# A change to a kernel

A Trainium2 kernel in raw Bass. Each change is traced through the code before it is run; then its result is given, and at the end why.

## The inputs

From the reference program:

~~~python
kernel_name = 'mk_adj_ffn_d2_adj_r2_a0d0bd'
~~~

The reference program's inputs, by name, type and shape:

~~~text
x: float32 [5000, 128]
adj: float32 [5000, 5000]
L0_gnn_h0: float32 [5000, 128]
L0_gnn_y: float32 [5000, 16]
L0_ffn_Wr: float32 [128, 8]
L0_ffn_W1s: float32 [128, 512]
L0_ffn_b1s: float32 [512]
L0_ffn_W2s: float32 [512, 128]
L0_ffn_b2s: float32 [128]
L0_ffn_W1p: float32 [8, 128, 512]
L0_ffn_b1p: float32 [8, 512]
L0_ffn_W2p: float32 [8, 512, 128]
L0_ffn_b2p: float32 [8, 128]
L1_gnn_weight: float32 [257, 128]
L1_gnn_bias: float32 [128]
L1_ffn_gate_w: float32 [128, 8]
L1_ffn_gate_b: float32 [8]
L1_ffn_W1: float32 [8, 128, 256]
L1_ffn_b1: float32 [8, 256]
L1_ffn_W2: float32 [8, 256, 128]
L1_ffn_b2: float32 [8, 128]
~~~

## The kernel

This version passes the check below. Parts that the changes do not touch are left out, as marked.

~~~python
from contextlib import ExitStack
import numpy as np
import concourse.bass as bass
from concourse import mybir
ALU = mybir.AluOpType
ACT = mybir.ActivationFunctionType
F32 = mybir.dt.float32
F32R = mybir.dt.float32r
BF16 = mybir.dt.bfloat16
U32 = mybir.dt.uint32
AX = mybir.AxisListType
N = 5000
P = 128
D = 128
CW = 512
CH = -(-N // CW)
NB = CH * CW // P
TB = CW // P
CLS = 16
E = 8
# ... lines 21 to 32 left out
A_STEPS = {"aggregate": 0, "residual": 9, "stats": 10, "var": 11, "power": 12, "norm": 13, "turn": 16,
           "copy": 17, "router": 19, "logits": 20, "exp": (21, 22, 23, 24), "top": (26, 27, 28),
           "turn_mask": 30, "copy_mask": 31, "write_mask": 32, "spread": 2, "high": 38, "low": 40}
TILE = CW
REGION = (CH + 1) * CW
# ... lines 38 to 47 stand in the diff
A_FIRST = {"top": (33, 35, 37), "turn_mask": 39, "copy_mask": 41, "write_mask": 41, "exp": (22, 23, 24, 25)}
Z_FIRST = {}
Z_LAST = {}
class Layer:
    def __init__(self, name, shared, per_expert, down_lag, steps, first, last):
# ... lines 53 to 59 left out
        self.steps, self.first, self.last = steps, {**steps, **first}, {**steps, **last}
# ... lines 61 to 68 left out
        same = [x for x in range(e) if self.down_bank(x) == self.down_bank(e)]
        if same:
            return chunk * self.experts + same[-1] + 1
        same = [x for x in range(self.experts) if self.down_bank(x) == self.down_bank(e)]
        return (chunk - 1) * self.experts + same[-1] + 1
def kernel_body(nc, x_t, adj_in, adj_out, h0_t, y_t, wr0, w1s, b1_0, w2s, b2_0,
                                  w1p, w2p, wg, wg_bias, gate_w, gate_b, w1_1, b1_1, w2_1, b2_1, out):
    ctx = ExitStack()
    place = {}
    def sb(name, shape, dt=F32):
        t = ctx.enter_context(nc.sbuf_tensor(name, shape, dt))
        place[name] = nc.sbuf_base - int(np.prod(shape[1:])) * mybir.dt.size(dt)
        return t
    def over(name, shape, old):
        return nc.alloc_sbuf_tensor_at(name, shape, F32R, offset=place[old])
    def psum(name):
        return ctx.enter_context(nc.psum_tensor(name, [P, CW], F32))
    def sem(name):
        return ctx.enter_context(nc.semaphore(name))
    LA, LZ = Layer("a", 1, 4, 2, A_STEPS, A_FIRST, {}), Layer("b", 0, 2, 4, Z_STEPS, Z_FIRST, Z_LAST)
    xres = sb("xres", [P, NB, D])
# ... lines 90 to 99 left out
    ring = sb("ring", [P, 5, LB * CW])
# ... lines 101 to 108 left out
    absum = sb("absum", [P, CW])
    aggf = sb("aggf", [P, CW])
    xnc = sb("xnc", [P, TB, D])
# ... lines 112 to 146 left out
    red2 = sb("red2", [P, TB])
    maskt = sb("maskt", [E, CW])
    WZ = LZ.hidden * P
# ... lines 150 to 153 left out
    def xnl(b):
        return xnl_chunk(b // TB)[:, b % TB * D:(b % TB + 1) * D]
    adj_over_w2 = over("adj_over_w2", [P, 2, 4, CW], "w2")
    adj_over_m = nc.alloc_sbuf_tensor_at("adj_over_m", [P, 2, CW], F32R, offset=place["m"] + 2 * CW * 4)
    def adj_part(low, b):
# ... lines 159 to 168 stand in the diff
    def late_sb(name, shape, dt=F32, home="mabs"):
        t = nc.alloc_sbuf_tensor_at(name, shape, dt, offset=place[home] + spare[home])
        spare[home] += -(-int(np.prod(shape[1:])) * mybir.dt.size(dt) // 32) * 32
        assert spare[home] <= {"mabs": 2 * CW * 4, "absum": CW * 4}[home]
        return t
    upper = late_sb("upper", [P, P], BF16)
    every = late_sb("every", [P, P], BF16)
    oh = late_sb("oh", [P, TB, E], BF16)
    e1 = late_sb("e1", [P, TB])
    e2 = late_sb("e2", [P, TB])
    pos = late_sb("pos", [P, TB, E])
# ... lines 180 to 186 stand in the diff
    over_limit = late_sb("over_limit", [P, E, CH])
    ntile = late_sb("ntile", [P, E])
    cum = late_sb("cum", [P, E])
    shift = late_sb("shift", [P, E])
    passed = late_sb("passed", [P, TILES, E])
    shifted = late_sb("shifted", [P, TILES, E])
# ... lines 193 to 200 stand in the diff
    dbank = [psum("d0"), psum("d1")]
    misc = psum("misc")
# ... lines 203 to 209 stand in the diff
    x_landed = [sem(f"x_landed{i}") for i in range(4)]
    weights_landed = sem("weights_landed")
    up_landed = sem("up_landed")
# ... lines 213 to 225 left out
    xn_last_landed = sem("xn_last_landed")
    xn_high = sem("xn_high")
    xn_low, xn_low_odd = sem("xn_low"), sem("xn_low_odd")
# ... lines 229 to 246 stand in the diff
    aux_landed = sem("aux_landed")
    weights2_landed = sem("weights2_landed")
    graph_weights_landed = sem("graph_weights_landed")
# ... lines 250 to 275 left out
    def wait(eng, s, value):
        if isinstance(value, int) and value <= 0:
            return
        eng.wait_ge(s, value)
# ... lines 280 to 283 left out
    def blks(chunk):
        return bass.ds(chunk * TB, TB)
    def pipeline(eng, iteration, to=CH + 3):
# ... lines 287 to 304 left out
    def add_abs(eng, k, b):
        wait(eng, abs_made, k * NB + b + 1)
        wait(eng, abs_added, k * (NB - 1) + b - 1)
        eng.tensor_tensor(absum[:], mabs[:, b % 2, :], absum[:], ALU.add).then_inc(abs_added, 1)
# ... lines 309 to 323 left out
        return 16 * (DEFER * LOADS // 4 + (k - DEFER) * (LOADS // 2) + l // 2 + 1)
    def y_in(j, c):
        at = (2 * j + c) * CW
# ... lines 327 to 336 stand in the diff
        return part.bitcast(F32) if what == "down" else part
    def tile_bias(t, what, hb=0):
        at = 6 * D + {"up": hb, "down": 2}[what]
        return wb[:, t % WB_BUFS, at:at + 1].bitcast(F32)
    def up_weights(e):
        raw = ffn[:] if e < LA.shared else maskb[:, e - LA.shared, :]
        return raw, slice(e * LA.per_expert * P, (e + 1) * LA.per_expert * P)
# ... lines 344 to 348 left out
    def _(sp):
        def load_x(i):
            sp.dma_start(xres[:, i * 10:(i + 1) * 10, :], x_t[:, i * 10:(i + 1) * 10, :]).then_inc(x_landed[i], 16)
# ... lines 352 to 435 left out
        sp.dma_start(wgs, wg[0:2 * D, :].rearrange("(g d) o -> d g o", g=2)).then_inc(graph_weights_landed, 16)
        sp.dma_start(wedge, wg[2 * D:2 * D + 1, :].to_broadcast([P, D])).then_inc(graph_weights_landed, 16)
        sp.dma_start(wbias, wg_bias.to_broadcast([P, D])).then_inc(graph_weights_landed, 16)
# ... lines 439 to 441 left out
                         ).then_inc(ring2_landed[l % 5], 16)
        for l in range(5, LOADS):
            z_load(0, l)
# ... lines 445 to 451 stand in the diff
            row = sp.value_load(base_u[0:1, e:e + 1], min_val=0, max_val=(e + 1) * REGION - 2 * TILE)
            sp.dma_start(rows_dram[bass.ds(row, 2 * TILE), :].rearrange("(p q) d -> p q d", p=P), null_rows[:]
                         ).then_inc(rows_filled, 16)
        sp.dma_start(rows_dram[NULL_TILE:, :].rearrange("(p q) d -> p q d", p=P), null_rows[:, 0:TILE // P, :]
                     ).then_inc(rows_filled, 16)
        sp.wait_ge(table_made, 1)
# ... lines 458 to 466 stand in the diff
            e = sp.value_load(table[0:1, 1, t:t + 1], min_val=0, max_val=E - 1)
# ... lines 468 to 479 stand in the diff
            for t in range(TB):
                last = pe.transpose(misc[:, t * P:(t + 1) * P], src(t), ident[:])
            last.then_inc(done, 1)
# ... lines 483 to 490 left out
        def down(L, S, j, hb):
            e, part = divmod(hb, L.per_expert)
            d, at, first, last = dbank[L.down_bank(e)], slice(hb * D, (hb + 1) * D), part == 0, part == L.per_expert - 1
# ... lines 494 to 496 left out
            pe.matmul(d[:], w2[:, hb, :], h[:, hb % H_BUFS, :], start=first, stop=last).then_inc(S["down_made"], 1)
# ... lines 498 to 502 left out
        def turn_mask(L, S, j):
            wait(pe, S["mask_made"], j + 1)
            for t in range(TB):
                last = pe.transpose(misc[0:E, t * P:(t + 1) * P], mask[:, t, :], ident[:])
# ... lines 507 to 513 stand in the diff
            flat = oh[:].rearrange("p t e -> p (t e)")
            pe.matmul(misc[:, 0:TB * E], upper[:], flat, start=True, stop=False, skip_group_check=True)
            for d in range(1, TB):
                pe.matmul(misc[:, d * E:TB * E], every[:], flat[:, 0:(TB - d) * E], start=False, stop=False,
                          skip_group_check=True)
            for t in range(TB):
                last = pe.matmul(misc[:, TB * E:(TB + 1) * E], every[:], oh[:, t, :], start=False, stop=t == TB - 1,
                                 skip_group_check=True)
            last.then_inc(rank_made, 1)
        def router(L, S, j, which):
            wait(pe, S["xnf_made"], j + 1)
            for t in range(TB):
                last = pe.matmul(misc[:, t * E:(t + 1) * E], xnf[:, t * P:(t + 1) * P], wr[:, which, :],
                                 start=True, stop=True)
            last.then_inc(S["router_made"], 1)
# ... lines 529 to 535 left out
        def a_iteration(k, agg, mid, run_ffn, end):
            L, S = LA, SA
            for s in range(STEPS):
# ... lines 539 to 546 left out
                if run_ffn:
                    if isinstance(k, int) and k == 2 and s == 0:
                        pe.wait_ge(up_split, LA.experts)
# ... lines 550 to 567 left out
                if mid and s == 1:
# ... lines 569 to 571 left out
                    for t in range(TB):
                        last = pe.matmul(misc[:, t:t + 1], absum[:, t * P:(t + 1) * P], ones[:],
                                         start=True, stop=True)
                    last.then_inc(rowsum_made, 1)
# ... lines 576 to 591 left out
        def z_iteration(k, agg, mid):
            L, S = LZ, SZ
            for s in range(STEPS):
# ... lines 595 to 615 left out
                if mid and s == L.at("product", k):
# ... lines 617 to 621 left out
                    for t in range(TB):
                        pe.matmul(misc[:, t * P:(t + 1) * P], auxf[:, t * P:(t + 1) * P], wgs[:, 0, :],
                                  start=True, stop=False)
                        last = pe.matmul(misc[:, t * P:(t + 1) * P], aggf[:, t * P:(t + 1) * P], wgs[:, 1, :],
                                         start=False, stop=True)
                    last.then_inc(S["agg_turned"], 1)
# ... lines 628 to 634 left out
        def turn_in(t):
            pe.wait_ge(xt_landed[t % XT_BUFS], 16 * (t // XT_BUFS + 1))
            wait(pe, tile_low, t)
            for q in range(TB):
                last = pe.transpose(sbank[0][:, q * P:(q + 1) * P], tile_rows(t)[:, q, :], ident[:])
            last.then_inc(tile_turned, 1)
        def turn_out(t):
            pe.wait_ge(yt_made, t + 1)
            wait(pe, yo_made, t)
            for q in range(TB):
                last = pe.transpose(sbank[1][:, q * P:(q + 1) * P], (ffn, term)[t % 2][:, q * P:(q + 1) * P], ident[:])
            last.then_inc(yt_turned, 1)
        def tile_up_part(t, hb):
            n, u = t * LZ.per_expert + hb, ubank[hb % 2]
            pe.wait_ge(tile_low, t + 1)
            if hb == 0:
                pe.wait_ge(wb_landed[t % WB_BUFS], 16 * (t // WB_BUFS + 1))
# ... lines 652 to 655 left out
        def tile_down_part(t, hb):
# ... lines 657 to 660 left out
            pe.matmul(dbank[t % 2][:], tile_part(t, "down", hb), h[:, n % H_BUFS, :], start=hb == 0,
                      stop=hb == LZ.per_expert - 1).then_inc(tile_down, 1)
# ... lines 663 to 675 left out
    def _(act):
# ... lines 677 to 681 left out
        def y_high_copy(c):
            act.wait_ge(yraw_landed[min(c, 2)], 16 * 4)
            raw, at = y_piece(c)
            act.copy(ysta[:, at], raw).then_inc(y_high, 1)
        def iteration(L, S, k, agg, mid, run_ffn, bias):
            j = k - 1
            for s in range(STEPS):
                if L is LA and isinstance(k, int) and k == 0 and s % Y_BLOCKS == 0 and s // Y_BLOCKS + 1 < Y_PIECES:
                    y_high_copy(s // Y_BLOCKS + 1)
                if L is LA and isinstance(k, int) and k == 1 and 20 <= s < 20 + LA.experts:
                    act.wait_ge(up_landed, 32)
                    raw, at = up_weights(s - 20)
                    act.copy(w1h[:, at], raw).then_inc(up_high, 1)
                    if s == 20:
                        act.wait_ge(small_landed, 16 * 7)
                if L is LZ and agg and s < NB:
                    if isinstance(k, int) and k == 0 and s % TB == 0:
                        c = s // TB
                        act.wait_ge(xn_last_landed if c == CH - 1 else xn_landed, 16)
                        act.copy(xnh[:, c * TB:(c + 1) * TB, :], xn[:, c * TB:(c + 1) * TB, :]).then_inc(xn_high, 1)
# ... lines 702 to 707 left out
                if L is LZ and isinstance(k, int) and k == 0 and s == 5:
                    act.wait_ge(SA["experts_added"], CH * LA.experts)
# ... lines 710 to 713 left out
                if L is LZ and isinstance(k, int) and k == 1 and s == 3:
                    act.wait_ge(up_landed, 48)
                    act.copy(w1h[:, 0:WZ], stage[:, 0:WZ]).then_inc(up_high, 1)
                if L is LZ and isinstance(k, int) and k == 2 and s == 3:
                    act.wait_ge(dispatch_set, 1)
                    act.copy(biases[:, :, 0:2], b1z[:].rearrange("p (e f) -> p e f", e=E))
                    act.copy(biases[:, :, 2:4], b2z[:].unsqueeze(2).to_broadcast([P, E, 2])).then_inc(biases_joined, 1)
                    act.wait_ge(biases_joined, 1)
                    act.wait_ge(up_split, LA.experts + 1)
# ... lines 723 to 728 left out
                if mid and s == L.at("aggregate", k):
                    wait(act, S["agg_blocks"], k * NB)
                    wait(act, S["agg_turned"], j)
                    act.copy(aggf[:], abank[:]).then_inc(S["aggf_made"], 1)
# ... lines 733 to 747 left out
                if mid and L is LA and s == L.at("copy_mask", k):
                    wait(act, S["mask_turned"], j + 1)
                    wait(act, S["mask_written"], 16 * j)
                    act.copy(maskt[:], misc[0:E, :]).then_inc(S["maskt_made"], 1)
                if mid and L is LA and s == L.at("write_mask", k):
                    wait(act, S["maskt_made"], j + 1)
                    act.dma_start(mask_dram[bass.ds(j, 1)].rearrange("o e n -> (o e) n"), maskt[:]
                                  ).then_inc(S["mask_written"], 16)
                if mid and L is LZ and s == L.at("copy_aux", k):
                    wait(act, aux_turned, j + 1)
                    wait(act, S["agg_turned"], j)
                    wait(act, abs_made, CH * NB)
                    act.copy(auxf, misc[:]).then_inc(auxf_made, 1)
                if mid and s == L.at("copy", k):
# ... lines 762 to 770 stand in the diff
                        wait(act, S["up_made"], (k - 1) * L.hidden)
                    act.copy(xnfh[:], xnf[:]).then_inc(S["xnf_high"], 1)
        def spread_mask(L, S, j):
            wait(act, S["mask_written"], 16 * (j + 1))
            wait(act, S["experts_added"], L.experts * j)
            act.wait_ge(up_split, LA.experts)
            act.dma_start(maskb[:].rearrange("p e n -> p (e n)"),
                          mask_dram[bass.ds(j, 1)].rearrange("o e n -> o (e n)")
                          .to_broadcast([P, E * CW])).then_inc(S["maskb_landed"], 16)
        y_high_copy(0)
        pipeline(act, lambda k, agg, mid, run_ffn, end: iteration(LA, SA, k, agg, mid, run_ffn, b1), CH + 2)
        act.wait_ge(SA["down_made"], CH * LA.hidden)
        act.wait_ge(s_made, CH * NB)
        z_pipeline(act, lambda k, agg, mid: iteration(LZ, SZ, k, agg, mid, False, b1z))
        def tile_high_part(t):
            act.wait_ge(tile_turned, t + 1)
            wait(act, tile_up, t * LZ.per_expert)
            act.copy(xnfh[:], sbank[0][:]).then_inc(tile_high, 1)
# ... lines 789 to 794 left out
                act.activation(h[:, n % H_BUFS, :], ubank[hb % 2][:], ACT.Gelu, bias=tile_bias(t, "up", hb)
                               ).then_inc(tile_gelu, 1)
            if t + 1 < TILES:
                tile_high_part(t + 1)
        for j in range(CH):
            act.wait_ge(out_made, j + 1)
            act.dma_start(out[:, j * TB:(j + 1) * TB, :], xres[:, j * TB:(j + 1) * TB, :]).then_inc(out_written, 16)
        act.wait_ge(out_written, 16 * CH)
    @block.vector
    def _(dve):
        def norm_stats(stat_at, src, chain):
            carry(dve, dve_carried)
            for t in range(TB):
                last = dve.bn_stats(stats[:, stat_at + t, :], src(t))
            last.then_inc(chain, 1)
        def norm_var(stat_at, chain, base, var_ready):
            dve.wait_ge(chain, base + 1)
            carry(dve, dve_carried)
            for t in range(TB):
                last = dve.bn_aggr(mv[:, stat_at + t, :], stats[:, stat_at + t, :])
            last.then_inc(chain, 1)
            dve.wait_ge(chain, base + 2)
            dve.tensor_scalar(vareps[:, stat_at:stat_at + TB], mv[:, stat_at:stat_at + TB, 1], LN_EPS, None, ALU.add
                              ).then_inc(var_ready, 1)
        def norm_apply(stat_at, src, dst, rstd_ready, count, done):
            dve.wait_ge(rstd_ready, count)
            for t in range(TB):
                last = dve.tensor_scalar(dst[:, t, :], src(t), mv[:, stat_at + t, 0:1],
                                         rstd[:, stat_at + t:stat_at + t + 1], ALU.subtract, ALU.mult)
            last.then_inc(done, 1)
        def rows_of(j):
            return lambda t: xres[:, bass.ds(j * TB + t, 1), :].rearrange("p o d -> p (o d)")
# ... lines 827 to 830 left out
        def router_logits(S, j, biased):
# ... lines 832 to 834 left out
            if biased:
                dve.tensor_tensor(lg[:], v, gateb[:], ALU.add).then_inc(S["router_chain"], 1)
# ... lines 837 to 839 left out
            dve.tensor_reduce(red2[:], lg[:], AX.X, ALU.max).then_inc(S["router_chain"], 1)
            wait(dve, S["router_chain"], 2 * j + 2)
            dve.tensor_tensor(lg[:], lg[:], spread(red2), ALU.subtract).then_inc(S["lg_made"], 1)
# ... lines 843 to 845 left out
        def top_two(S, j, part, over_all):
            count = [(0, 6, 11)[part]]
            def step(ins):
                count[0] += 1
                ins.then_inc(S["mask_chain"], 1)
                dve.wait_ge(S["mask_chain"], TOP_STEPS * j + count[0])
# ... lines 852 to 857 left out
            if part == 0:
                wait(dve, S["exp_made"], TB * (j + 1))
                if over_all:
                    dve.wait_ge(dispatch_set, 1)
                wait(dve, posn_read if over_all else S["mask_turned"], j)
                one_hot(first, ex, e1 if over_all else red)
                step(dve.scalar_tensor_tensor(ex2[:], first[:], -2.0, ex[:], ALU.mult, ALU.add))
            elif part == 1:
                one_hot(second, ex2, e2 if over_all else red)
            elif over_all:
                dve.tensor_tensor(oh[:], first[:], second[:], ALU.add).then_inc(oh_made, 1)
# ... lines 869 to 876 stand in the diff
                step(dve.tensor_tensor(second[:], second[:], ex[:], ALU.mult))
                step(dve.tensor_reduce(red[:], second[:], AX.X, ALU.add))
                step(dve.reciprocal(red2[:], red[:]))
                assert count[0] == TOP_STEPS
                dve.tensor_tensor(mask[:], second[:], spread(red2), ALU.mult).then_inc(S["mask_made"], 1)
        def place_rows(j):
            def step(ins, at):
                ins.then_inc(place_chain, 1)
                dve.wait_ge(place_chain, 4 * j + at)
            wait(dve, rank_made, j + 1)
            step(dve.tensor_tensor(pos[:], misc[:, 0:TB * E].rearrange("p (t e) -> p t e", t=TB),
                                   base[:].unsqueeze(1).to_broadcast([P, TB, E]), ALU.add), 1)
            if not (isinstance(j, int) and j == CH - 1):
                dve.tensor_tensor(base_u[:], misc[:, TB * E:(TB + 1) * E], base[:], ALU.add).then_inc(base_counted, 1)
            dve.tensor_tensor(base[:], misc[:, TB * E:(TB + 1) * E], base[:], ALU.add).then_inc(posn_read, 1)
            step(dve.tensor_tensor(first[:], pos[:], first[:], ALU.mult), 2)
# ... lines 893 to 898 stand in the diff
            if s == L.at("logits", k):
                router_logits(S, j, biased)
            for part in range(3):
                if s == L.at("top", k)[part]:
                    top_two(S, j, part, biased)
            if L is LA and s == L.at("low", k):
                norm_low(S, j)
            if L is LZ and s == L.at("place", k):
                place_rows(j)
        def add_expert(L, S, j, e, bias):
# ... lines 909 to 912 left out
            if e < L.shared:
                dve.tensor_scalar(ffn[:], d[:], bias[:, e:e + 1], None, ALU.add).then_inc(S["experts_added"], 1)
# ... lines 915 to 926 left out
            dve.tensor_tensor(ffn[:], ffn[:], term[:], ALU.add).then_inc(S["experts_added"], 1)
        def input_stats(i, part):
            if part == 0:
                dve.wait_ge(x_landed[i], 16)
            for b in (i * 10 + 2 * part, i * 10 + 2 * part + 1):
                last = dve.bn_stats(stats0[:, b, :], xres[:, b, :])
            if part == 4:
                last.then_inc(setup_chain, 1)
        def input_var(i):
            piece = slice(i * 10, i * 10 + 10)
            dve.wait_ge(setup_chain, 3 * i + 1)
            for b in range(i * 10, i * 10 + 10):
                last = dve.bn_aggr(mv[:, b, :], stats0[:, b, :])
            last.then_inc(setup_chain, 1)
            dve.wait_ge(setup_chain, 3 * i + 2)
            dve.tensor_scalar(vareps[:, piece], mv[:, piece, 1], LN_EPS, None, ALU.add).then_inc(setup_chain, 1)
        def input_norm(i, part):
            dve.wait_ge(setup_rstd, i + 1)
            for b in (i * 10 + 2 * part, i * 10 + 2 * part + 1):
                last = dve.tensor_scalar(xn[:, b, :], xres[:, b, :], mv[:, b, 0:1], rstd[:, b:b + 1],
                                         ALU.subtract, ALU.mult)
            last.then_inc(xn_ready, 1)
# ... lines 949 to 957 left out
        def a_end(k, s):
            S, j = SA, k - 3
            if s == 5:
                wait(dve, S["ffn_turned"], j + 1)
                dve.tensor_tensor(xres[:, blks(j), :], xres[:, blks(j), :],
                                  misc[:].rearrange("p (t d) -> p t d", t=TB), ALU.add).then_inc(S["end_chain"], 1)
# ... lines 964 to 971 left out
        def a_iteration(k, agg, mid, run_ffn, end):
            L, S = LA, SA
            for s in range(STEPS):
# ... lines 975 to 991 left out
                if agg and s < NB:
# ... lines 993 to 998 left out
                    dve.tensor_tensor(m[:, s % M_BUFS, :], sbank[s % 2][:],
                                      ring[:, in_slot(k, l), (s % LB) * CW:(s % LB + 1) * CW], ALU.mult).then_inc(m_made, 1)
# ... lines 1001 to 1003 left out
                if edges and s % LB == 2 and s < NB:
# ... lines 1005 to 1008 left out
                    dve.tensor_tensor_reduce(late[:, i % 2, 0, :], late[:, i % 2, 0, :], late[:, i % 2, 1, :],
                                             1.0, 0.0, ALU.mult, ALU.add, xpart[:, i:i + 1]).then_inc(late_read, 1)
                if edges and 1 <= s <= NB:
# ... lines 1012 to 1019 left out
                    dve.tensor_tensor_reduce(junk[:, b % 2, :], ring[:, l % 2, piece], ring[:, 2 + l % 2, piece],
                                             1.0, 0.0, ALU.mult, ALU.add, rpart[:, b:b + 1]).then_inc(edges_read, 1)
                if edges and s == NB + 1:
                    wait(dve, edges_read, (k - DEFER + 1) * NB)
                    wait(dve, redge_chain, 3 * (k - DEFER) + 1)
                    dve.tensor_tensor(redge[:], redge[:], rpart[:], ALU.add).then_inc(redge_chain, 1)
                    wait(dve, late_read, (k - DEFER + 1) * XPER)
                    some = redge[:, bass.ds((k - DEFER) * XB, XB)]
                    for c in range(DEFER):
                        wait(dve, redge_chain, 3 * (k - DEFER) + 2 + c)
                        dve.tensor_tensor(some, some, xpart[:, c * XB:(c + 1) * XB], ALU.add).then_inc(redge_chain, 1)
                if mid and s == 2:
# ... lines 1032 to 1037 left out
                    dve.tensor_scalar(rinv[:], rinv[:], 1.0 - ALPHA, None, ALU.mult).then_inc(rl_chain, 1)
                if end:
                    a_end(k, s)
                if mid and s == L.at("residual", k):
# ... lines 1042 to 1048 left out
                    for t in range(TB):
                        row = xres[:, bass.ds(j * TB + t, 1), :].rearrange("p o d -> p (o d)")
                        last = dve.scalar_tensor_tensor(row, misc[:, t * P:(t + 1) * P], rinv[:, t:t + 1], row,
                                                        ALU.mult, ALU.add)
                    last.then_inc(S["mid_chain"], 1)
# ... lines 1054 to 1058 left out
                if mid and s == L.at("norm", k):
                    j = k - 1
                    wait(dve, S["xnc_turned"], j)
# ... lines 1062 to 1067 left out
        def z_iteration(k, agg, mid):
            L, S = LZ, SZ
            for s in range(STEPS):
# ... lines 1071 to 1081 left out
                if mid and s == L.at("bias", k):
                    xs = xres[:, blks(k - 1), :]
# ... lines 1084 to 1087 left out
                if mid and s == L.at("edge", k):
                    j = k - 1
                    wait(dve, S["mid_chain"], 5 * j + 1)
                    for t in range(TB):
                        row = xres[:, bass.ds(j * TB + t, 1), :].rearrange("p o d -> p (o d)")
                        last = dve.scalar_tensor_tensor(row, wedge, redge[:, bass.ds(j * TB + t, 1)], row,
                                                        ALU.mult, ALU.add)
                    last.then_inc(S["mid_chain"], 1)
                if mid and s == L.at("residual", k):
                    j = k - 1
                    xs = xres[:, blks(j), :]
                    wait(dve, S["mid_chain"], 5 * j + 2)
                    wait(dve, S["agg_turned"], j + 1)
                    dve.tensor_tensor(xs, xs, misc[:].rearrange("p (t d) -> p t d", t=TB), ALU.add
                                      ).then_inc(S["mid_chain"], 1)
                if mid and s == L.at("stats", k):
                    wait(dve, S["mid_chain"], 5 * (k - 1) + 3)
                    norm_stats(0, rows_of(k - 1), S["mid_chain"])
                if mid and s == L.at("var", k):
                    norm_var(0, S["mid_chain"], 5 * (k - 1) + 3, S["mid_var"])
                if mid and s == L.at("norm", k):
                    j = k - 1
# ... lines 1110 to 1116 stand in the diff
        def make_table():
            count = [0]
            def step(ins):
                count[0] += 1
                ins.then_inc(table_chain, 1)
                dve.wait_ge(table_chain, count[0])
            def over_tiles(r):
                return r.unsqueeze(1).to_broadcast([P, TILES, E])
            dve.wait_ge(posn_read, CH)
            step(dve.tensor_tensor(ntile[:], base[:], start[:], ALU.subtract))
            step(dve.tensor_tensor(over_limit[:], ntile[:].unsqueeze(2).to_broadcast([P, E, CH]), limit[:], ALU.is_gt))
            step(dve.tensor_reduce(ntile[:], over_limit[:], AX.X, ALU.add))
            step(dve.tensor_copy(cum[:], ntile[:]))
            for e in range(1, E):
                step(dve.tensor_tensor(cum[:, e:e + 1], cum[:, e - 1:e], ntile[:, e:e + 1], ALU.add))
            dve.tensor_scalar(shift[:], ntile[:], -float(TILE), float(REGION), ALU.mult, ALU.add)
            step(dve.tensor_tensor(passed[:], over_tiles(cum[:]), tiles[:].unsqueeze(2).to_broadcast([P, TILES, E]),
                                   ALU.is_le))
            dve.tensor_reduce(tile_e[:], passed[:], AX.X, ALU.add)
            step(dve.tensor_tensor(shifted[:], passed[:], over_tiles(shift[:]), ALU.mult))
            step(dve.tensor_reduce(tile_row[:], shifted[:], AX.X, ALU.add))
# ... lines 1138 to 1152 stand in the diff
            if t + 1 < TILES:
                tile_low_part(t + 1)
            if t > 0:
                tile_out(t - 1)
            dve.wait_ge(tile_down, (t + 1) * LZ.per_expert)
            wait(dve, yt_turned, t - 1)
            dve.tensor_scalar((ffn, term)[t % 2][:], dbank[t % 2][:], tile_bias(t, "down"), None, ALU.add
# ... lines 1160 to 1170 stand in the diff
        pool.memset(euler[:], float(np.e))
        pool.memset(ones[:], 1.0)
        pool.iota(prio[:], [[0, TB], [-1, E]], base=E, channel_multiplier=0, allow_small_or_imprecise_dtypes=True)
        pool.memset(ident[:], 0.0).then_inc(ident_zeroed, 1)
        pool.wait_ge(ident_zeroed, 1)
        pool.affine_select(out=ident[:], in_=ident[:], compare_op=ALU.not_equal, fill=1.0, base=0,
                           pattern=[[-1, P]], channel_multiplier=1).then_inc(consts_set, 1)
# ... lines 1178 to 1185 left out
        def exponential(S, j, t):
            if t == 0:
                wait(pool, S["lg_made"], j + 1)
                wait(pool, S["mask_made"] if S is SA else oh_made, j)
            pool.tensor_tensor(ex[:, t, :], euler[:, t, :], lg[:, t, :], ALU.pow).then_inc(S["exp_made"], 1)
        def a_end(k, s):
            if s == 8:
                power(TB, SA["end_var"], SA["end_rstd"], k - 2)
            if s == 11:
                wait(pool, SA["xnext_made"], k - 2)
                carry(pool, pool_carried)
                pool.dma_start(xn_dram[:, blks(k - 3), :], xnext[:]).then_inc(SA["xnext_written"], 16)
        def a_iteration(k, agg, mid, run_ffn, end):
            for s in range(STEPS):
# ... lines 1200 to 1210 left out
                if agg and s == 12:
                    wait(pool, SA["mid_chain"], 4 * (k - 1) + 1)
                    carry(pool, pool_carried)
                    pool.dma_start(aux[:], h0_t[:, blks(k), :]).then_inc(h0_landed, 16)
        pipeline(pool, a_iteration, CH + 2)
        def dispatch_consts():
            pool.wait_ge(rowsum_made, CH)
            pool.memset(every[:], 1.0).then_inc(ones_set, 1)
            pool.wait_ge(ones_set, 1)
            pool.affine_select(out=upper[:], in_=every[:], compare_op=ALU.is_gt, fill=0.0, base=0,
                               pattern=[[1, P]], channel_multiplier=-1)
# ... lines 1222 to 1234 stand in the diff
                    a_end(CH + 2, s)
                    if s == 13:
                        pool.wait_ge(SA["xnext_written"], 16 * CH)
# ... lines 1238 to 1243 left out
                if isinstance(k, int) and k == 1 and s == 4:
                    pool.wait_ge(up_high, LA.experts + 1)
                    pool.wait_ge(up_landed, 48)
                    split_low(pool, w1l[:, 0:WZ], stage[:, 0:WZ], w1h[:, 0:WZ]).then_inc(up_split, 1)
                if mid and s == LZ.at("load_aux", k):
                    wait(pool, aux_turned, k - 1)
                    carry(pool, pool_carried)
                    pool.dma_start(aux[:], xn_dram[:, blks(k - 1), :]).then_inc(aux_landed, 16)
                for t in range(TB):
                    if mid and s == LZ.at("exp", k)[t]:
                        exponential(SZ, k - 1, t)
                if mid and s == LZ.at("power", k):
# ... lines 1256 to 1262 stand in the diff
                    carry(pool, pool_carried)
                    for t in range(TB):
# ... lines 1265 to 1279 stand in the diff
    from concourse import mybir as _mybir
    from concourse.bass_utils import run_bass_kernel_spmd as _run
    a = {k: np.asarray(v) for k, v in inputs.items()}
# ... lines 1283 to 1327 left out
~~~

## The check

Each version is built for the chip and then run in the instruction-level simulator with its race detector on. The run must end, and the outputs must be finite and agree with the reference within bounds. A version can fail by a data race, a semaphore race, a deadlock, NaN or inf, wrong values, a read of memory that it has not written, or a refusal by the build. The simulator fills memory that was never written with NaN and refuses most reads of bytes that still belong to an earlier tile.

## Change 1, to the kernel above

~~~diff
--- before.py
+++ after.py
@@ -38,10 +38,8 @@
 TILES = (2 * CH * CW + E * (TILE - 1)) // TILE
 NULL_TILE = E * REGION
 SLOTS = NULL_TILE + TILE
-ROW = D + 2
-IDC, WTC = D, D + 1
+ROW = D
 XT_BUFS, WB_BUFS, YO_BUFS = 4, 3, 2
-NO_ROW = 2.0
 Z_STEPS = {"bias": 1, "edge": 2, "load_aux": 3, "turn_aux": 7, "copy_aux": 9, "product": 10, "aggregate": 1,
            "residual": 11, "stats": 12, "var": 13, "power": 14, "norm": 16, "turn": 18, "copy": 19, "router": 20,
            "logits": 21, "exp": (23, 25, 27, 29), "top": (31, 32, 34), "rank": 36, "place": 38, "scatter": 40}
@@ -159,10 +157,10 @@
         return adj_over_w2[:, low, b % ADJ_BUFS, :] if b % ADJ_BUFS < 4 else adj_over_m[:, low, :]
     def at_xn(name, shape, dt, offset):
         return nc.alloc_sbuf_tensor_at(name, shape, dt, offset=place["xn"] + offset)
-    xrow = at_xn("xrow", [P, TB, 2, ROW], F32, 0)
-    null_rows = at_xn("null_rows", [P, 2 * TILE // P, ROW], F32, 8 * ROW * 4)
-    xt = at_xn("xt", [P, XT_BUFS, TB, ROW], F32, 8 * ROW * 4)
-    yo = at_xn("yo", [P, YO_BUFS, TB, D], F32, (8 + 4 * XT_BUFS) * ROW * 4)
+    xrow = at_xn("xrow", [P, TB, ROW], F32, 0)
+    null_rows = at_xn("null_rows", [P, 2 * TILE // P, ROW], F32, 4 * ROW * 4)
+    xt = at_xn("xt", [P, XT_BUFS, TB, ROW], F32, 4 * ROW * 4)
+    yo = at_xn("yo", [P, YO_BUFS, TB, D], F32, (4 + 4 * XT_BUFS) * ROW * 4)
     WCOLS = 6 * D + 4
     wb = nc.alloc_sbuf_tensor_at("wb", [P, WB_BUFS, WCOLS], F32R, offset=place["maskb"])
     spare = {"mabs": 0, "absum": 0}
@@ -180,7 +178,10 @@
     base = late_sb("base", [P, E])
     start = late_sb("start", [P, E])
     idx = late_sb("idx", [P, TB, 2], U32)
-    tokid = late_sb("tokid", [P, 2, NB], U32)
+    slot = late_sb("slot", [P, 2 * NB])
+    ahead = late_sb("ahead", [P, 2 * NB], F32, "absum")
+    gather = late_sb("gather", [P, 2 * NB], U32, "absum")
+    weight = late_sb("weight", [P, NB, 2], F32, "absum")
     limit = late_sb("limit", [P, E, CH])
     tiles = late_sb("tiles", [P, TILES])
     base_u = late_sb("base_u", [P, E], U32)
@@ -193,8 +194,8 @@
     tile_e = late_sb("tile_e", [P, TILES], F32, "absum")
     tile_row = late_sb("tile_row", [P, TILES], F32, "absum")
     table = late_sb("table", [P, 2, TILES], U32, "absum")
+    behind = nc.alloc_sbuf_tensor_at("behind", [P, 2 * NB, E - 1], F32, offset=place["m"] + 2 * CW * 4)
     biases = late_sb("biases", [P, E, 4], F32, "absum")
-    ids = late_sb("ids", [P, YO_BUFS, TB], U32, "absum")
     sbank = [psum("s0"), psum("s1")]
     abank = psum("agg")
     ubank = [psum("u0"), psum("u1")]
@@ -203,7 +204,7 @@
     mask_dram = nc.dram_tensor("mask_scratch", [CH, E, CW], F32, kind="Internal").ap()
     rows_dram = nc.dram_tensor("rows_scratch", [SLOTS, ROW], F32, kind="Internal").ap()
     blob_dram = nc.dram_tensor("blob_scratch", [E, P, WCOLS], F32, kind="Internal").ap()
-    y_dram = nc.dram_tensor("y_scratch", [2 * P * NB, D], F32, kind="Internal").ap()
+    y_dram = nc.dram_tensor("y_scratch", [TILES * TILE, D], F32, kind="Internal").ap()
     xn_dram = nc.dram_tensor("xn_scratch", [P, NB, D], F32, kind="Internal").ap()
     consts_set = sem("consts_set")
     ident_zeroed, ones_set, dispatch_set = sem("ident_zeroed"), sem("ones_set"), sem("dispatch_set")
@@ -229,18 +230,17 @@
     adj_high, adj_low = sem("adj_high"), sem("adj_low")
     biases_joined, blob_written = sem("biases_joined"), sem("blob_written")
     oh_made, rank_made, posn_read, idx_made = sem("oh_made"), sem("rank_made"), sem("posn_read"), sem("idx_made")
-    row_doubled = sem("row_doubled")
     rows_scattered, rows_filled = sem("rows_scattered"), sem("rows_filled")
     null_set, base_counted = sem("null_set"), sem("base_counted")
     place_chain = sem("place_chain")
     table_chain = sem("table_chain")
-    table_made = sem("table_made")
+    table_made, gather_made = sem("table_made"), sem("gather_made")
     xt_landed = [sem(f"xt_landed{i}") for i in range(XT_BUFS)]
     wb_landed = [sem(f"wb_landed{i}") for i in range(WB_BUFS)]
     tile_turned, tile_high, tile_low = sem("tile_turned"), sem("tile_high"), sem("tile_low")
     tile_up, tile_gelu, tile_down = sem("tile_up"), sem("tile_gelu"), sem("tile_down")
     yt_made, yt_turned, yo_made = sem("yt_made"), sem("yt_turned"), sem("yo_made")
-    y_scattered = [sem(f"y_scattered{i}") for i in range(YO_BUFS)]
+    y_stored = [sem(f"y_stored{i}") for i in range(YO_BUFS)]
     y_landed = [sem(f"y_landed{i}") for i in range(CH)]
     sum_chain = sem("sum_chain")
     out_made = sem("out_made")
@@ -327,10 +327,6 @@
         return ring[:].rearrange("p l n -> p (l n)")[:, at:at + CW].rearrange("p (b d) -> p b d", b=TB)
     def tile_rows(t):
         return xt[:, t % XT_BUFS, :, 0:D]
-    def tile_ids(t):
-        return xt[:, t % XT_BUFS, :, IDC:IDC + 1].bitcast(U32).rearrange("p q o -> p (q o)")
-    def tile_weights(t):
-        return xt[:, t % XT_BUFS, :, WTC:WTC + 1].to_broadcast([P, TB, D])
     def tile_part(t, what, hb):
         at = {"up_high": hb * D, "up_low": (2 + hb) * D, "down": (4 + hb) * D}[what]
         part = wb[:, t % WB_BUFS, at:at + D]
@@ -445,7 +441,7 @@
         with sp.Fori(1, CH) as k:
             for l in range(LOADS):
                 z_load(k, l)
-        sp.wait_ge(null_set, 2)
+        sp.wait_ge(null_set, 1)
         sp.wait_ge(base_counted, CH - 1)
         sp.wait_ge(rows_scattered, 16 * 2 * TB * (CH - 1))
         for e in range(E):
@@ -458,9 +454,13 @@
         sp.wait_ge(rows_filled, 16 * (E + 1))
         sp.wait_ge(blob_written, 16 * 4)
         sp.wait_ge(rows_scattered, 16 * 2 * NB)
+        def store_tile(t):
+            sp.wait_ge(yo_made, t + 1)
+            sp.dma_start(y_dram[t * TILE:(t + 1) * TILE, :].rearrange("(p q) d -> p q d", q=TB), yo[:, t % YO_BUFS, :, :]
+                         ).then_inc(y_stored[t % YO_BUFS], 16)
         for t in range(TILES):
             row = sp.value_load(table[0:1, 0, t:t + 1], min_val=0, max_val=SLOTS - TILE)
-            wait(sp, yo_made, t - XT_BUFS + 1)
+            wait(sp, tile_turned, t - XT_BUFS + 1)
             sp.dma_start(xt[:, t % XT_BUFS, :, :],
                          rows_dram[bass.ds(row, TILE), :].rearrange("(p q) d -> p q d", q=TB)
                          ).then_inc(xt_landed[t % XT_BUFS], 16)
@@ -468,12 +468,10 @@
             wait(sp, yt_made, t - WB_BUFS + 1)
             sp.dma_start(wb[:, t % WB_BUFS, :].bitcast(F32), blob_dram[bass.ds(e, 1)].rearrange("o p f -> (o p) f")
                          ).then_inc(wb_landed[t % WB_BUFS], 16)
-        for i in range(YO_BUFS):
-            sp.wait_ge(y_scattered[i], 16 * TB * len(range(i, TILES, YO_BUFS)))
-        for j in range(CH):
-            for c in range(2):
-                sp.dma_start(y_in(j, c), y_dram.rearrange("(c p b) d -> c p b d", c=2, p=P)[c, :, j * TB:(j + 1) * TB, :]
-                             ).then_inc(y_landed[j], 16)
+            if t >= WB_BUFS + 1:
+                store_tile(t - WB_BUFS - 1)
+        for t in range(TILES - WB_BUFS - 1, TILES):
+            store_tile(t)
     @block.tensor
     def _(pe):
         def transposes(src, done):
@@ -507,7 +505,7 @@
             last.then_inc(S["mask_turned"], 1)
         def turn_norm(L, S, j):
             wait(pe, S["xnc_made"], j + 1)
-            transposes(lambda t: xnc[:, t, :] if L is LA else xrow[:, t, 0, 0:D], S["xnc_turned"])
+            transposes(lambda t: xnc[:, t, :] if L is LA else xrow[:, t, :], S["xnc_turned"])
         def count_ranks(j):
             pe.wait_ge(dispatch_set, 1)
             wait(pe, oh_made, j + 1)
@@ -762,9 +760,6 @@
                     wait(act, S["xnc_turned"], j + 1)
                     wait(act, S["xnf_split"] if L is LA else S["router_made"], j)
                     act.copy(xnf[:], misc[:]).then_inc(S["xnf_made"], 1)
-                    if L is LZ:
-                        wait(act, S["xnc_made"], j + 1)
-                        act.copy(xrow[:, :, 1, 0:D], xrow[:, :, 0, 0:D]).then_inc(row_doubled, 1)
                 if mid and L is LA and s == L.at("high", k):
                     wait(act, S["xnf_made"], j + 1)
                     if run_ffn:
@@ -869,8 +864,7 @@
                 step(dve.tensor_reduce(red[:], ex[:], AX.X, ALU.add))
                 step(dve.reciprocal(red2[:], red[:]))
                 for c, top in enumerate((e1, e2)):
-                    step(dve.tensor_tensor(xrow[:, :, c, WTC], top[:], red2[:], ALU.mult))
-                    dve.tensor_copy(xrow[:, :, c, IDC].bitcast(U32), tokid[:, c, blks(j)])
+                    step(dve.tensor_tensor(weight[:, blks(j), c], top[:], red2[:], ALU.mult))
                 assert count[0] == TOP_STEPS
             else:
                 step(dve.tensor_tensor(second[:], first[:], second[:], ALU.add))
@@ -893,6 +887,9 @@
             dve.tensor_reduce(e1[:], first[:], AX.X, ALU.add)
             step(dve.tensor_tensor(second[:], pos[:], second[:], ALU.mult), 3)
             step(dve.tensor_reduce(e2[:], second[:], AX.X, ALU.add), 4)
+            kept = slot[:].rearrange("p (b c) -> p b c", c=2)
+            dve.tensor_copy(kept[:, blks(j), 0], e1[:])
+            dve.tensor_copy(kept[:, blks(j), 1], e2[:])
             dve.tensor_copy(idx[:, :, 0], e1[:])
             dve.tensor_copy(idx[:, :, 1], e2[:]).then_inc(idx_made, 1)
         def router_parts(L, S, s, k, j, biased):
@@ -1110,7 +1107,7 @@
                     wait(dve, rows_scattered, 16 * 2 * TB * j)
                     if isinstance(k, int) and k == 1:
                         dve.wait_ge(xn_low_odd, CH // 2)
-                    norm_apply(0, rows_of(j), xrow[:, :, 0, 0:D], S["mid_rstd"], j + 1, S["xnc_made"])
+                    norm_apply(0, rows_of(j), xrow, S["mid_rstd"], j + 1, S["xnc_made"])
                 if mid:
                     router_parts(L, S, s, k, k - 1, True)
         z_pipeline(dve, z_iteration)
@@ -1138,15 +1135,20 @@
             step(dve.scalar_tensor_tensor(tile_row[:], tiles[:], float(TILE), tile_row[:], ALU.mult, ALU.add))
             dve.tensor_scalar(table[:, 0, :], tile_row[:], float(NULL_TILE), None, ALU.min)
             dve.tensor_scalar(table[:, 1, :], tile_e[:], float(E - 1), None, ALU.min).then_inc(table_made, 1)
+            step(dve.tensor_tensor(behind[:], slot[:].unsqueeze(2).to_broadcast([P, 2 * NB, E - 1]),
+                                   start[:, 1:E].unsqueeze(1).to_broadcast([P, 2 * NB, E - 1]), ALU.is_ge))
+            step(dve.tensor_tensor(behind[:], behind[:], shift[:, 0:E - 1].unsqueeze(1).to_broadcast([P, 2 * NB, E - 1]),
+                                   ALU.mult))
+            step(dve.tensor_reduce(ahead[:], behind[:], AX.X, ALU.add))
+            dve.tensor_tensor(gather[:], slot[:], ahead[:], ALU.subtract).then_inc(gather_made, 1)
         def tile_low_part(t):
             dve.wait_ge(tile_high, t + 1)
             dve.tensor_tensor(xnfl[:], sbank[0][:], xnfh[:].bitcast(F32), ALU.subtract).then_inc(tile_low, 1)
         def tile_out(t):
-            wait(dve, y_scattered[t % YO_BUFS], 16 * TB * (t // YO_BUFS))
-            dve.tensor_copy(ids[:, t % YO_BUFS, :], tile_ids(t))
+            wait(dve, y_stored[t % YO_BUFS], 16 * (t // YO_BUFS))
             dve.wait_ge(yt_turned, t + 1)
-            dve.tensor_tensor(yo[:, t % YO_BUFS, :, :], sbank[1][:].rearrange("p (q d) -> p q d", q=TB),
-                              tile_weights(t), ALU.mult).then_inc(yo_made, 1)
+            dve.tensor_copy(yo[:, t % YO_BUFS, :, :], sbank[1][:].rearrange("p (q d) -> p q d", q=TB)
+                            ).then_inc(yo_made, 1)
         make_table()
         tile_low_part(0)
         for t in range(TILES):
@@ -1160,11 +1162,15 @@
                               ).then_inc(yt_made, 1)
         tile_out(TILES - 1)
         for j in range(CH):
-            xs = xres[:, j * TB:(j + 1) * TB, :]
-            dve.wait_ge(y_landed[j], 32)
-            dve.tensor_tensor(xs, xs, y_in(j, 0), ALU.add).then_inc(sum_chain, 1)
-            dve.wait_ge(sum_chain, j + 1)
-            dve.tensor_tensor(xs, xs, y_in(j, 1), ALU.add).then_inc(out_made, 1)
+            dve.wait_ge(y_landed[j], 32 * TB)
+            for c in range(2):
+                if c:
+                    dve.wait_ge(sum_chain, j + 1)
+                for t in range(TB):
+                    b = j * TB + t
+                    last = dve.scalar_tensor_tensor(xres[:, b, :], y_in(j, c)[:, t, :], weight[:, b, c:c + 1], xres[:, b, :],
+                                                    ALU.mult, ALU.add)
+                last.then_inc(out_made if c else sum_chain, 1)
     @block.gpsimd
     def _(pool):
         pool.memset(mhalf[:], -0.5)
@@ -1222,13 +1228,10 @@
             pool.iota(base[:], [[REGION, E]], base=0, channel_multiplier=0, allow_small_or_imprecise_dtypes=True)
             pool.iota(start[:], [[REGION, E]], base=0, channel_multiplier=0, allow_small_or_imprecise_dtypes=True)
             pool.iota(limit[:], [[0, E], [TILE, CH]], base=0, channel_multiplier=0, allow_small_or_imprecise_dtypes=True)
-            pool.iota(tiles[:], [[1, TILES]], base=0, channel_multiplier=0, allow_small_or_imprecise_dtypes=True)
-            pool.iota(tokid[:], [[P * NB, 2], [1, NB]], base=0, channel_multiplier=NB).then_inc(dispatch_set, 1)
+            pool.iota(tiles[:], [[1, TILES]], base=0, channel_multiplier=0, allow_small_or_imprecise_dtypes=True).then_inc(dispatch_set, 1)
             pool.wait_ge(xn_low, CH // 2)
             pool.wait_ge(xn_low_odd, CH // 2)
             pool.memset(null_rows[:], 0.0).then_inc(null_set, 1)
-            pool.wait_ge(null_set, 1)
-            pool.memset(null_rows[:, :, IDC], NO_ROW).then_inc(null_set, 1)
         def z_iteration(k, agg, mid):
             for s in range(STEPS):
                 if isinstance(k, int) and k == 0:
@@ -1256,7 +1259,6 @@
                     power(0, SZ["mid_var"], SZ["mid_rstd"], k)
                 if mid and s == LZ.at("scatter", k):
                     j = k - 1
-                    wait(pool, row_doubled, j + 1)
                     wait(pool, idx_made, j + 1)
                     if isinstance(k, int) and k == CH:
                         pool.wait_ge(rows_filled, 16 * (E + 1))
@@ -1265,15 +1267,18 @@
                         for c in range(2):
                             pool.indirect_dma_start(
                                 out=rows_dram, out_offset=bass.IndirectOffsetOnAxis(ap=idx[:, t, c:c + 1], axis=0),
-                                in_=xrow[:, t, c, :], in_offset=None).then_inc(rows_scattered, 16)
+                                in_=xrow[:, t, :], in_offset=None).then_inc(rows_scattered, 16)
         z_pipeline(pool, z_iteration)
-        for t in range(TILES):
-            pool.wait_ge(yo_made, t + 1)
-            for q in range(TB):
-                pool.indirect_dma_start(
-                    out=y_dram, out_offset=bass.IndirectOffsetOnAxis(ap=ids[:, t % YO_BUFS, q:q + 1], axis=0),
-                    in_=yo[:, t % YO_BUFS, q, :], in_offset=None, bounds_check=2 * P * NB - 1, oob_is_err=False
-                    ).then_inc(y_scattered[t % YO_BUFS], 16)
+        pool.wait_ge(gather_made, 1)
+        for i in range(YO_BUFS):
+            pool.wait_ge(y_stored[i], 16 * len(range(i, TILES, YO_BUFS)))
+        for j in range(CH):
+            for t in range(TB):
+                for c in range(2):
+                    pool.indirect_dma_start(
+                        out=y_in(j, c)[:, t, :], out_offset=None, in_=y_dram,
+                        in_offset=bass.IndirectOffsetOnAxis(ap=gather[:, 2 * (j * TB + t) + c:2 * (j * TB + t) + c + 1], axis=0)
+                        ).then_inc(y_landed[j], 16)
     ctx.close()
 def kernel(**inputs):
     import concourse.bacc as _bacc
~~~

### Trace

1. The diff, hunk by hunk.
- `ROW` goes from 130 to 128; `IDC`, `WTC` and `NO_ROW` go.
- `xrow` becomes [P,4,128], and `null_rows`, `xt`, `yo` move inside `xn`.
- `tokid` goes. `slot` enters home `mabs`; `ahead`, `gather`, `weight` enter `absum`; `behind` lies over `m`; `ids` goes.
- `y_dram` becomes [TILES*TILE, D].
- `row_doubled` goes, `gather_made` enters, `y_scattered` becomes `y_stored`.
- SP: `null_set` wait 1, `xt` reuse on `tile_turned`, `store_tile`, no `y_in` loads.
- PE: `turn_norm` reads `xrow[:, t, :]`. ACT: row doubling removed.
- DVE: `weight`, `kept`, the gather table, a plain copy in `tile_out`, weighted final sums.
- Pool: no `tokid`, one null memset, no `row_doubled` wait, gathers from `y_dram`.

2. Constants. CH = 10, NB = 40, TB = 4, REGION = 5632. TILES = (10240 + 8·511)//512 = 14328//512 = 27. NULL_TILE = 45056, SLOTS = 45568, and `y_dram` has 13824 rows.

3. Do the late tensors fit? Home `mabs`: upper 256, every 256, oh 64, e1 32, e2 32, pos 128, base 32, start 32, idx 32, slot 320, limit 320, tiles 128, base_u 32, over_limit 320, ntile, cum and shift 96, passed 864, shifted 864. The sum is 3808 of 4096. Home `absum`: three times 320, tile_e 128, tile_row 128, table 224, biases 128, which is 1568 of 2048. Both assertions hold.

4. The `xn` overlay. `xrow` takes bytes 0 to 2048, `null_rows` 2048 to 6144, `xt` 2048 to 10240, `yo` 10240 to 14336; `xn` has 20480. Does the new `xrow` meet a live reader? It covers chunk 0 only, inside its old range of 4160 bytes, and the guard `dve.wait_ge(xn_low_odd, CH // 2)` is kept. `null_rows` now covers chunks 1 and 2; its memset waits for both `xn_low` and `xn_low_odd` at 5. It shares bytes with `xt` slots 0 and 1, and `sp.wait_ge(rows_filled, 16 * (E + 1))` stands before the first `xt` load. Closed.

5. The removed `row_doubled` wait. Could a scatter read `xrow` before the norm lands? The scatter still has `wait(pool, idx_made, j + 1)`. `idx_made` follows `rank_made`, which follows `oh_made`, the exponentials, logits and the PE turn after `xnc_made`. In the other direction, the norm for j waits for `rows_scattered` at 128·j, and each earlier scatter comes after its chunk's PE turn, so both readers of `xrow` are finished. The ACT wait on `xnc_made` guarded only the removed copy.

6. `weight` and `slot` as first written. Is `absum` still live as row sums? Part 0 waits for `dispatch_set`, which Pool raises after `pool.wait_ge(rowsum_made, CH)`, after the last PE read of `absum`. `dispatch_set` now sits on the `tiles` iota, again the last one. `TOP_STEPS` still counts four steps in part 2, because the removed copy was never a step. `slot` copies `e1` and `e2` after `place_chain` 4·j+4, just as `idx` does. Columns 2b and 2b+1 hold the two choices of block b; the last chunk writes columns 72 to 79, so all 80 are written.

7. `behind` over `m`, 80·7·4 = 2240 bytes from offset 4096, inside `adj_over_m`. Could PE still be reading an adjacency block there? `make_table` starts with `dve.wait_ge(posn_read, CH)`. The last `posn_read` needs chunk 9's residual, which waits for `agg_turned` 10; that needs `aggf`, and ACT copies it only after `agg_blocks` 400. Every aggregation matmul has finished. Other overlays on `m` are in left-out lines, but any in these bytes would share them with `adj_over_m`.

8. The gather arithmetic. For a row of expert e, `is_ge` against starts 1 to 7 is one for indices up to e, so the sum of `shift[0..e-1]` is `ahead`. `shift` is REGION − 512·ntile, so slot − ahead is 512·(tiles of earlier experts) + rank. The tile table maps tile t to row 512·t plus the same shifts, and `store_tile` writes with the load's `(p q)` layout. With expert 0 holding 600 rows (2 tiles), slot 5632 of expert 1 gives 5632 − (5632 − 1024) = 1024, tile 2 row 0. All values are integers below 2^24, exact in fp32. The steps order `behind` and `ahead`; `shift` is written before the stepped `passed`. The U32 output from fp32 inputs has the form already used for `base_u`.

9. SP, PE and DVE in the tile loop. At t = 4 SP waits for `tile_turned` 1, meaning tile 0's transposes are done; with ids and weights gone, PE is the only reader of `xt`. Then `yt_made` 2, then `store_tile(0)` waits for `yo_made` 1. DVE trip 1 runs `tile_out(0)` before its `yt_made` 2, so the store adds no block.
Could `tile_out(u)` and the stores wait on each other? `tile_out(u)` in trip u+1 needs store(u−2), issued at SP trip u+2, which needs `yt_made` u and `yo_made` u−1, both from DVE trips up to u−1. At u = 10, store(8) is issued at SP trip 12 after trip 9. No cycle.
At the end t = 26 stores 22, then 23 to 26 follow; `tile_out(26)` waits for `y_stored[0]` 208 = 16·13, for tiles 0, 2, ..., 24.

10. `y_stored` counts. Store u+2 follows `yo_made` u+3, whose copy waited for store u, so one store per semaphore is in flight. The final waits are 224 and 208, for 14 and 13 tiles. The Trainium skill's DMA page says the full count is what means landed, and Pool waits for it before any gather, so all 13824 rows are written.

11. The gathers. Offsets are `gather[:, n:n+1]`, a [P,1] U32 column guarded by `gather_made`. Outputs are [P,128] pieces of `ring`, with the last at (19·512 + 3·128). Is the ring still read? The `y_stored` wait lies after all tile work, and thus after layer b. The Trainium skill lists indirect DMA on GPSIMD as its place. Indices stay below 27·512. Each `y_landed[j]` gets 8·16 = 128, and DVE waits for 32·4 = 128, the full sum, so completion order does not matter.

12. Final sums. y·weight + xres uses column `weight[:, b, c:c+1]`, matching gather column 2b+c. The pass for c = 1 waits for `sum_chain` j+1, one increment per j. `out_made` comes on its last instruction, as ACT expects. `tile_out` copies one PSUM input to F32 SBUF, and `turn_out` still waits on `yo_made`.

13. Weighing. No fault was found. The riskiest new access is the gather of `y_dram` through `gather`, closed by `pool.wait_ge(gather_made, 1)` and the full `y_stored` waits; the next is `behind` over `m`, closed by `posn_read`. The remaining doubt is overlays in left-out lines. The forecast is a pass.

Verdict before the run: it passes the check (chance of passing: 86 in 100).

### Result

The version passed the check. It also gave the right result on a Trainium2 chip.

## Why change 1 passed

A near version failed with a data race:

~~~text
RaceCondition: Single-core race (core 0)
WRITE(y_scratch) without proper synchronization with prior op WRITE(y_scratch) that updates y_stored0 to 208, but this WRITE only waited on y_stored0 >= 192. Both are SDMA packets (numbered per (queue, engine) ring, over the whole run, in the order their producers registered them): prior is packets on HWDGE queue of SP (qSPDynamicHW) engines 0,1,2,3,4,5,6,7,8,9,10,11,12,13,14,15 (#597 on engine 0); current is packets on HWDGE queue of SP (qSPDynamicHW) engines 0,1,2,3,4,5,6,7,8,9,10,11,12,13,14,15 (#598 on engine 0): same ring (engine 0), but no packet from #597 up to (not including) #598 carr [cut]
[cut]
~~~

From that version to this one (the hunks that bear on the fault; 5 others are left out):

~~~diff
--- before.py
+++ after.py
@@ -202,5 +205,5 @@
     rows_dram = nc.dram_tensor("rows_scratch", [SLOTS, ROW], F32, kind="Internal").ap()
     blob_dram = nc.dram_tensor("blob_scratch", [E, P, WCOLS], F32, kind="Internal").ap()
-    y_dram = nc.dram_tensor("y_scratch", [SLOTS, D], F32, kind="Internal").ap()
+    y_dram = nc.dram_tensor("y_scratch", [TILES * TILE, D], F32, kind="Internal").ap()
     xn_dram = nc.dram_tensor("xn_scratch", [P, NB, D], F32, kind="Internal").ap()
     consts_set = sem("consts_set")
@@ -453,7 +456,6 @@
         sp.wait_ge(rows_scattered, 16 * 2 * NB)
         def store_tile(t):
-            row = sp.value_load(table[0:1, 0, t:t + 1], min_val=0, max_val=SLOTS - TILE)
             sp.wait_ge(yo_made, t + 1)
-            sp.dma_start(y_dram[bass.ds(row, TILE), :].rearrange("(p q) d -> p q d", q=TB), yo[:, t % YO_BUFS, :, :]
+            sp.dma_start(y_dram[t * TILE:(t + 1) * TILE, :].rearrange("(p q) d -> p q d", q=TB), yo[:, t % YO_BUFS, :, :]
                          ).then_inc(y_stored[t % YO_BUFS], 16)
         for t in range(TILES):
@@ -1133,4 +1136,10 @@
             dve.tensor_scalar(table[:, 0, :], tile_row[:], float(NULL_TILE), None, ALU.min)
             dve.tensor_scalar(table[:, 1, :], tile_e[:], float(E - 1), None, ALU.min).then_inc(table_made, 1)
+            step(dve.tensor_tensor(behind[:], slot[:].unsqueeze(2).to_broadcast([P, 2 * NB, E - 1]),
+                                   start[:, 1:E].unsqueeze(1).to_broadcast([P, 2 * NB, E - 1]), ALU.is_ge))
+            step(dve.tensor_tensor(behind[:], behind[:], shift[:, 0:E - 1].unsqueeze(1).to_broadcast([P, 2 * NB, E - 1]),
+                                   ALU.mult))
+            step(dve.tensor_reduce(ahead[:], behind[:], AX.X, ALU.add))
+            dve.tensor_tensor(gather[:], slot[:], ahead[:], ALU.subtract).then_inc(gather_made, 1)
         def tile_low_part(t):
             dve.wait_ge(tile_high, t + 1)
@@ -1268,5 +1278,5 @@
                     pool.indirect_dma_start(
                         out=y_in(j, c)[:, t, :], out_offset=None, in_=y_dram,
-                        in_offset=bass.IndirectOffsetOnAxis(ap=slot[:, j * TB + t, c:c + 1], axis=0)
+                        in_offset=bass.IndirectOffsetOnAxis(ap=gather[:, 2 * (j * TB + t) + c:2 * (j * TB + t) + c + 1], axis=0)
                         ).then_inc(y_landed[j], 16)
     ctx.close()
~~~

The easiest place to break is the new `store_tile`. Two stores can be in flight, one per `yo` buffer, because `tile_out(t)` waits only for the store two tiles earlier. They must therefore write different rows. `y_dram[t * TILE:(t + 1) * TILE, :]` ensures this: 27 ranges of 512 rows cover 13824 rows with no overlap.

The near version took its row from `table[0:1, 0, t:t + 1]`. There `make_table` clamps with `float(NULL_TILE), None, ALU.min`, so every tile past the used ones gets row 45056. The prior write raises `y_stored0` to 208, the 13th even store, so it is tile 24. The current write knows only 192, which is the wait of `tile_out(24)`, so it is tile 25; tile 26 would have waited for 208. Two used tiles never get the same row from the table, so the two writes can meet only in the null tile.

The deciding rule comes from the message and the Trainium skill's DMA page: adjacent packets on one ring are not ordered in their writes; a wait for the full completion count orders them.

Compact rows then need compact gather indices. `slot` minus `ahead` supplies them, and Pool waits for `gather_made`.

The trace in hindsight. The forecast was right. Steps 8 and 10 decide it: tile t is stored at its own 512 rows, and all 13824 rows have landed before a gather. The recounts hold: 3808 and 1568 bytes, waits 224 and 208, 128 per `y_landed`. The trace did not ask, however, whether stores in flight from the two `yo` buffers could meet in `y_dram`; step 10 counts them per semaphore only, and the disjoint rows follow from step 8 without being named as the protection. Step 7 left other overlays on `m` open, and step 11 did not check its last piece against the size of `ring`, whose `LB` stands in left-out lines; the passing run and the right chip result leave no sign of harm there.

To carry over. When stores from several buffers may be in flight and their DRAM row is computed at run time, check whether a clamp or padding value gives two of them the same row. Waiting on each buffer's own semaphore does not order the two writes.
